# A change to a kernel

A Trainium2 kernel in raw Bass. Each change is traced through the code before it is run; then its result is given, and at the end why.

## The inputs

From the reference program:

~~~python
kernel_name = 'mk_vit_tower_d2_tok_img1024_r4_897436'
~~~

The reference program's inputs, by name, type and shape:

~~~text
x: float32 [32, 3, 96, 96]
L0_tok_W_lin: float32 [256, 768]
L0_tok_b_lin: float32 [256]
L0_tok_class_token: float32 [1, 1, 256]
L0_tok_position_embeddings: float32 [1, 37, 256]
L0_attn_cond_in_W: float32 [256, 128]
L0_attn_rot_theta: float32 [64]
L0_attn_cond_norm_w: float32 [128]
L0_attn_delta_W: float32 [128, 784]
L0_attn_qkv_ramp_logit: float32 [3, 256]
L0_attn_beta_ramp_logit: float32 [16]
L0_attn_ctrl_W: float32 [256, 1056]
L0_attn_ctrl_b: float32 [1056]
L0_attn_q_conv_w: float32 [256, 4]
L0_attn_k_conv_w: float32 [256, 4]
L0_attn_v_conv_w: float32 [256, 4]
L0_attn_out_norm_w: float32 [16]
L0_attn_out_proj_W: float32 [256, 256]
L0_attn_out_proj_b: float32 [256]
L0_ffn_w1: float32 [1024, 256]
L0_ffn_conv_w: float32 [1024, 1, 3]
L0_ffn_conv_b: float32 [1024]
L0_ffn_w2: float32 [256, 1024]
L1_attn_Wq: float32 [16, 16, 256]
L1_attn_bq: float32 [16, 16]
L1_attn_Wk: float32 [16, 16, 256]
L1_attn_bk: float32 [16, 16]
L1_attn_Wv: float32 [16, 16, 256]
L1_attn_bv: float32 [16, 16]
L1_ffn_gate_w: float32 [32, 256]
L1_ffn_gate_bias: float32 [32]
L1_ffn_w_gate: float32 [32, 128, 256]
L1_ffn_w_up: float32 [32, 128, 256]
L1_ffn_w_down: float32 [32, 256, 128]
L1_ffn_sh_gate: float32 [256, 256]
L1_ffn_sh_up: float32 [256, 256]
L1_ffn_sh_down: float32 [256, 256]
~~~

## The kernel

This version passes the check below. Parts that the changes do not touch are left out, as marked.

~~~python
from contextlib import ExitStack
import numpy as np
import concourse.bass as bass
from concourse import mybir
F32, F16, BF16 = mybir.dt.float32, mybir.dt.float16, mybir.dt.bfloat16
ALU = mybir.AluOpType
ACT = mybir.ActivationFunctionType
AX = mybir.AxisListType.X
B, S, D, H = 32, 37, 256, 16
DH = D // H
T = B * S
NP = S - 1
FK = 3 * 16 * 16 // 128
NCH = 4
BC = B // NCH
CH = BC * S
HG, HJ = 4, 4
BW = 128
# ... lines 19 to 21 left out
NT = (T + 127) // 128
TP = NT * 128
LAST = T - (NT - 1) * 128
BP = B // 2
HALF = T // 2
HT = (HALF + 127) // 128
LEAD = 6
MAGIC = 12582912.0
NEG = -1.0e30
WS = 256.0
# ... lines 32 to 40 left out
EVENTS = (
# ... lines 42 to 45 left out
    + ["wlinh", "wlinl", "xth", "xtl", "condh", "condl", "ctrlh", "ctrll", "dwh", "dwl", "wouth", "woutl", "wqkh",
       "wqkl", "gwh", "gwl"]
    + [f"ln{i}_{k}" for i in range(1, 5) for k in ("sq", "rec", "xh", "xl")]
    + ["states", "csq", "crec", "chh", "chl", "dbh", "dbl"]
    + ["conv", "post", "qksq", "qkrec", "kqh", "kql", "vh", "vl"]
# ... lines 51 to 57 stand in the diff
    place, count = {}, {"act": 0, "dve": 0, "oq": 0}
    def add(key, who):
        count[who] += 1
        place[key] = (len(place), who, count[who])
# ... lines 62 to 120 left out
            add((what, f, q), "dve" if what == "f1" else "act")
    token_max("mx2")
    for q in range(NCH):
# ... lines 124 to 145 stand in the diff
    add(("lg",), "act")
    for n in range(5):
        add(("hR", n), "act")
# ... lines 149 to 151 left out
GROUPS = [(t, min(t + 8, S)) for t in range(0, S, 8)]
QGROUPS = [3, 4]
QROWS = GROUPS[QGROUPS[0]][0]
# ... lines 155 to 166 left out
    return [(g, g + 1), (g + 1, n)] if s_ + 1 == GROUPS[g][0] and g + 1 < n else [(g, n)]
def finals(s_):
    return s_ - s_ // 8
# ... lines 170 to 176 stand in the diff
def tower(nc, a, out, probe=None):
    place = plan_tiles()
    order = list(place)
    with ExitStack() as ctx:
        def sb(name, shape, dt=F32):
            return ctx.enter_context(nc.sbuf_tensor(name, shape, dt))
        def sem(name):
            return ctx.enter_context(nc.semaphore(name))
        ev = {name: sem(name) for name in EVENTS}
        own = {e: sem("own_" + e) for e in ("act", "dve", "pool")}
        filled = {"act": sem("filled_act"), "dve": sem("filled_dve")}
        emptied = {"act": sem("emptied_act"), "dve": sem("emptied_dve"), "row": ev["bcopy"], "oq": ev["oread"]}
        psum = ctx.enter_context(nc.psum_tensor("psum", [128, 8, 512], F32))
        banks = [psum[:, i] for i in range(8)]
        router_bank = {("lg",): 7, **{("hR", n): n % 3 for n in range(5)}, **{("cT", n): 7 for n in range(3)}}
        def bank(key):
            return banks[router_bank[key] if key in router_bank else place[key][0] % 8]
        def who(key):
            return place[key][1]
        def nth(key):
            return place[key][2]
        def full(eng, key):
            eng.wait_ge(filled[who(key)], nth(key))
        hT = sb("hT", [128, 2, T])
        xh = sb("xh", [128, 2, TP], F16)
        xl = sb("xl", [128, 2, TP], F16)
        ident = sb("ident", [128, 128])
        identh = sb("identh", [128, 128], F16)
# ... lines 205 to 208 left out
        hm = sb("hm", [128, 8])
        causal = sb("causal", [128, S])
# ... lines 211 to 213 left out
        arena = sb("arena", [128, ARENA])
        def carve(at, *shape, dt=F32, parts=128):
            n = int(np.prod(shape))
            words = n if dt == F32 else (n + 1) // 2
            assert at + words <= ARENA, (at, words)
            v = arena[0:parts, at:at + words]
            if dt != F32:
                v = v.bitcast(dt)
            names = "abcde"[:len(shape)]
            return v.rearrange(f"p ({' '.join(names)}) -> p {' '.join(names)}",
                               **{k: s for k, s in zip(names[1:], shape[1:])}) if len(shape) > 1 else v
        def sm(name, i=0, rows=slice(0, 128)):
            return small[rows, SMALL[name][0] + i:SMALL[name][0] + i + 1]
        def after(eng, key):
            eng.wait_ge(emptied[who(key)], nth(key))
        def cols(q, n=CH):
            return slice(q * n, (q + 1) * n)
        def seq(v):
            return v.rearrange("p (b s) -> p b s", s=S)
# ... lines 233 to 315 left out
        ft = carve(33964, T)
        fab = carve(33964, 2, T)
# ... lines 318 to 338 stand in the diff
        sg = carve(29424, HALF)
        t1 = carve(30016, HALF)
        ah = carve(30608, 2, HALF, dt=F16)
        al = carve(31200, 2, HALF, dt=F16)
        htok = carve(31792, NT, D)
# ... lines 344 to 355 left out
        wtot = carve(LG + 3600, 2, NT)
        res = carve(LG, HT, D)
        cT = carve(38016, T, parts=32)
        gwr = carve(44060, 2, NE)
        gwh = carve(44124, 2, NE, dt=F16)
# ... lines 361 to 366 stand in the diff
        def row(s_, n=1):
            g = s_ // 8
            return bank(("R", g))[:, 64 * (s_ - 8 * g):64 * (s_ - 8 * g + n)]
        def column(eng, dst, kind, s_, t0, t1, u):
            w = t1 - t0
# ... lines 372 to 380 left out
        def moe_sp(sp):
            def weights(i, s_):
                sp.dma_start(wraw[:, s_], a["wmoe"][i, s_]).then_inc(ev[f"wraw{s_}"], 16)
# ... lines 384 to 392 stand in the diff
            sp.wait_ge(ev["comb_out"], 16)
            for s_ in range(2):
                combine(0, 1, s_)
            for s_ in range(2):
                sp.wait_ge(ev["wlo"], s_ + LEAD + 1)
                weights((LEAD + 2) // 2, s_)
            for hf in range(2):
                base = NX * hf
                if hf == 0:
                    with sp.Fori(1, (NX - LEAD - 2) // 2) as i:
                        for s_ in range(2):
                            sp.wait_ge(ev["t1"], i * 2 + (s_ + 1))
                            combine(hf, i + 1, s_)
                            sp.wait_ge(ev["wlo"], i * 2 + (s_ + LEAD + 1))
# ... lines 407 to 410 left out
                with sp.Fori(first, NX // 2 - 1) as i:
                    for s_ in range(2):
                        sp.wait_ge(ev["t1"], i * 2 + (base + s_ + 1))
                        combine(hf, i + 1, s_)
                if hf == 0:
                    for s_ in range(2):
                        sp.wait_ge(ev["t1"], NX - 1 + s_)
                        combine(1, 1, s_)
                sp.wait_ge(ev["res"], hf + 1)
                sp.dma_start(out_rows[hf * HALF:hf * HALF + 512].rearrange("(i p) d -> p i d", p=128),
                             res[:, 0:4]).then_inc(ev["stored"], 16)
                sp.dma_start(out_rows[hf * HALF + 512:(hf + 1) * HALF], res[0:HALF - 512, 4]).then_inc(
                    ev["stored"], 16)
            sp.wait_ge(ev["stored"], 64)
# ... lines 425 to 433 stand in the diff
                    low(i, s_).then_inc(ev["wlo"], 1)
        def weight_high(act, i, s_, count):
            act.wait_ge(ev[f"wraw{s_}"], count)
            act.activation(W[:, i, s_, 0], wraw[:, s_], ACT.Copy, scale=WS).then_inc(ev["whi"], 1)
            act.activation(wraw[:, s_], wraw[:, s_], ACT.Copy, scale=WS).then_inc(ev["wsc"], 1)
        def moe_act(act, link):
            full(act, ("lg",))
            act.activation(scr, bank(("lg",))[:, 0:NT * NE].rearrange("p (i e) -> p i e", e=NE), ACT.Sigmoid).then_inc(emptied["act"], 1)
            after(act, ("lg",))
            for n in range(5):
                full(act, ("hR", n))
                for ti in (2 * n, 2 * n + 1):
                    _, _, m = half_tiles(ti // HT)[ti % HT]
                    ins = act.activation(htok[0:m, ti], bank(("hR", n))[0:m, (ti % 2) * D:(ti % 2) * D + D], ACT.Copy)
                    if ti % 2:
                        ins.then_inc(emptied["act"], 1)
# ... lines 450 to 452 left out
            def turn(e2, s_, first, loop):
# ... lines 454 to 456 left out
                act.activation(sg.rearrange("p (c t) -> p c t", c=2), psum[:, GATE_UP:GATE_UP + 2, 0:CH], ACT.Silu,
                               scale=1.0 / WS).then_inc(ev["silu"], 1)
# ... lines 459 to 568 left out
        def moe_pe(pe, product):
# ... lines 570 to 610 left out
            def down(hf, i, s_, e2, start=False, stop=False):
                pe.wait_ge(ev["al"], e2 + (s_ + 1))
                for t, _, m in half_tiles(0):
                    dst = psum[0:m, ACC + t // 2, (t % 2) * D:(t % 2) * D + D]
                    lo, hi = al[:, s_, 128 * t:128 * t + m], ah[:, s_, 128 * t:128 * t + m]
# ... lines 616 to 637 left out
        def _(sp):
            def load(dst, src, name):
                sp.dma_start(dst, src).then_inc(ev[name], 16)
# ... lines 641 to 652 left out
            load(wout_raw, a["wout"], "l_wout")
            after(sp, ("A", HJ - 1, 1, len(ASPLIT) - 1))
            load(w1raw, a["w1"], "l_w1")
            load(w2raw, a["w2"], "l_w1")
            after(sp, ("f2", 1, NCH - 1))
# ... lines 658 to 663 stand in the diff
                after(sp, PROBE[probe])
                sp.dma_start(out, hT[:]).then_inc(ev["stored"], 16)
                sp.wait_ge(ev["stored"], 16)
        @block.gpsimd
        def _(pool):
            chain = [0]
            def link(ins, hold=True):
                chain[0] += 1
                ins.then_inc(own["pool"], 1)
                if hold:
                    pool.wait_ge(own["pool"], chain[0])
# ... lines 675 to 695 left out
            for r in (0, 64):
                v = causal[r:r + 64, :]
                link(pool.affine_select(out=v, in_=v, pattern=[[-1, S]], compare_op=ALU.is_ge, fill=NEG, base=0,
                                     channel_multiplier=1))
# ... lines 700 to 705 stand in the diff
            link(pool.memset(eps[:, 1:2], 1e-6))
            link(pool.iota(tpos, pattern=[[1, S]], base=0, channel_multiplier=0, allow_small_or_imprecise_dtypes=True))
            link(pool.memset(keep_mask, 1.0))
            link(pool.memset(seq(keep_mask)[:, :, 0:1], 0.0))
# ... lines 710 to 738 left out
            for i in range(FC // 2):
                for k in range(3):
# ... lines 741 to 744 left out
                    else:
                        link(ins, hold=False)
            for i, f in enumerate(SCALED):
                if i == 0:
# ... lines 749 to 757 stand in the diff
            chain = [0]
            def link(ins, hold=True):
                chain[0] += 1
                ins.then_inc(own["act"], 1)
                if hold:
                    act.wait_ge(own["act"], chain[0])
            def norm(name, split=True):
# ... lines 765 to 768 left out
                act.activation(sd, bank((name, "v"))[:, 0:CH], ACT.Sqrt, bias=eps[:, 0:1]).then_inc(emptied["act"], 1)
                for q in range(NCH):
                    after(act, (name, "r", q))
                    if split:
                        act.activation(xh[:, :, cols(q)], xc[:, :, cols(q)], ACT.Copy).then_inc(ev[name + "_xh"], 1)
            act.wait_ge(ev["l_wlin"], 16)
            act.activation(wlinh, wlin, ACT.Copy).then_inc(ev["wlinh"], 1)
            for q in range(NCH):
                act.wait_ge(ev[f"l_x{q}"], 16)
                n = BC * NP
                act.activation(xth[:, :, cols(q, n)], xraw[:, :, cols(q, n)], ACT.Copy).then_inc(ev["xth"], 1)
# ... lines 780 to 797 left out
            for c in range(2):
                for q in range(NCH):
                    full(act, ("g", c, q))
                    act.activation(gate[:, c, cols(q)], bank(("g", c, q))[:, 0:CH], ACT.Silu,
                                           bias=sm("gb", c)).then_inc(emptied["act"], 1)
# ... lines 803 to 808 left out
            for q in range(NCH):
                full(act, ("db", q))
                act.activation(dbf[:, cols(q)], bank(("db", q))[0:32, 0:CH], ACT.Identity,
                                       bias=sm("dbb", rows=slice(0, 32))).then_inc(emptied["act"], 1)
# ... lines 813 to 871 left out
            for i, g in enumerate(QGROUPS):
                t0, t1 = GROUPS[g]
# ... lines 874 to 893 left out
            for f in range(0, FC, 2):
# ... lines 895 to 897 left out
                act.activation(fy, fh[:, 0], ACT.Identity, scale=sm("fcw", 3 * f + 1),
                                        bias=sm("fcb", f)).then_inc(ev["fy"], 1)
                for q in range(NCH):
                    full(act, ("fc", f + 1, q))
                    act.activation(sil[:, f + 1, cols(q)], bank(("fc", f + 1, q))[:, 0:CH], ACT.Silu,
                                   bias=sm("fcb", f + 1)).then_inc(emptied["act"], 1)
# ... lines 904 to 913 left out
            norm("ln3")
            act.wait_ge(ev["l_wqkv"], 16)
# ... lines 916 to 952 stand in the diff
        def _(dve):
            chain = [0]
            def link(ins, hold=True):
                chain[0] += 1
                ins.then_inc(own["dve"], 1)
                if hold:
                    dve.wait_ge(own["dve"], chain[0])
            def norm(name, split=True):
                for q in range(NCH):
                    full(dve, (name, "m", q))
                    mean = bank((name, "m", q))[:, 0:CH].unsqueeze(1).to_broadcast([128, 2, CH])
                    dve.tensor_tensor(xc[:, :, cols(q)], hT[:, :, cols(q)], mean, ALU.subtract).then_inc(emptied["dve"], 1)
                    after(dve, (name, "m", q))
                after(dve, (name, "v"))
                dve.reciprocal(sd, sd).then_inc(ev[name + "_rec"], 1)
                for q in range(NCH):
                    full(dve, (name, "r", q))
                    dve.tensor_tensor(xc[:, :, cols(q)], xc[:, :, cols(q)], bank((name, "r", q))[
                        :, 0:CH].unsqueeze(1).to_broadcast([128, 2, CH]), ALU.mult).then_inc(emptied["dve"], 1)
                    if q == NCH - 1:
                        after(dve, (name, "r", q))
                for q in range(NCH if split else 0):
                    dve.wait_ge(ev[name + "_xh"], q + 1)
                    dve.tensor_tensor(xl[:, :, cols(q)], xc[:, :, cols(q)], xh[:, :, cols(q)],
                                               ALU.subtract).then_inc(ev[name + "_xl"], 1)
# ... lines 978 to 1272 left out
            for f in range(FC):
                if f in SCALED:
                    dve.wait_ge(ev["scaled"], SCALED.index(f) + 1)
# ... lines 1276 to 1279 left out
            for q in range(NCH):
                for c in range(2):
# ... lines 1282 to 1286 left out
                    dve.tensor_tensor(hT[:, c, cols(q)], hT[:, c, cols(q)], ft[:, cols(q)], ALU.add).then_inc(emptied["dve"], 1)
                    after(dve, ("f2", c, q))
            norm("ln3")
            for c in range(2):
                link(dve.tensor_scalar(hT[:, c], hT[:, c], sm("bv", c), None, ALU.add))
            dve.wait_ge(ev["wqkh"], 1)
# ... lines 1293 to 1358 stand in the diff
                    src = bank(("OT", n))[:, c * 202:c * 202 + 202].rearrange("p (b t) -> p b t", t=101)
                    dst = hT[:, c, 4 * n * S:4 * (n + 1) * S].rearrange("p (b r t) -> p r b t", r=2, t=S)
                    for r in range(2):
                        ins = dve.tensor_tensor(dst[:, r], dst[:, r], src[:, :, 64 * r:64 * r + S], ALU.add)
                        if c and r:
                            ins.then_inc(emptied["dve"], 1)
# ... lines 1365 to 1370 left out
        def _(pe):
            def fill(key):
                n = place[key][0]
                if n >= 8:
                    after(pe, order[n - 8])
                return banks[n % 8]
            def product(dst, wh, wl, mh, ml, start, stop):
                pe.matmul(dst, wh, mh, start=start, stop=False)
                pe.matmul(dst, wh, ml, start=False, stop=False)
                return pe.matmul(dst, wl, mh, start=False, stop=stop)
            def norm(name, source):
                for q in range(NCH):
                    after(pe, source(q))
                    ps = fill((name, "m", q))[:, 0:CH]
                    pe.matmul(ps, mean_ones[:], hT[:, 0, cols(q)], start=True, stop=False)
                    pe.matmul(ps, mean_ones[:], hT[:, 1, cols(q)], start=False, stop=True).then_inc(filled[who((name, "m", q))], 1)
                bk = fill((name, "v"))
                for q in range(NCH):
                    pe.wait_ge(ev[name + "_sq"], q + 1)
                    ps = bk[32 * q:32 * q + 32, 0:CH]
# ... lines 1391 to 1394 left out
                for q in range(NCH):
                    rows = slice(32 * q, 32 * q + 32)
# ... lines 1397 to 1399 left out
            for q in range(NCH):
                pe.wait_ge(ev["xtl"], q + 1)
                for c in range(2):
                    ps = fill(("tok", c, q))[:, 0:n]
# ... lines 1404 to 1411 left out
            for i in range(2):
                for q in range(NCH):
                    pe.wait_ge(ev["ln1_xl"], q + 1)
                    ps = fill(("p", i, q))[:, 0:CH]
# ... lines 1416 to 1549 left out
            def token_max(name):
                for n in range(3):
                    bk = fill((name, "t", n))
# ... lines 1553 to 1557 left out
                for kind, row in (("r", 1), ("m", 3)):
                    for n in range(3):
                        bk = fill((name, kind, n))
# ... lines 1561 to 1571 left out
            for what, f in FORDER:
                for q in range(NCH):
                    if what == "f1":
                        ps = fill(("f1", f, q))[:, 0:CH]
                        w = slice(128 * f, 128 * f + 128)
                        pe.matmul(ps, w1q[:, 0, w], xq[:, 0, cols(q)], start=True, stop=False)
                        pe.matmul(ps, w1q[:, 1, w], xq[:, 1, cols(q)], start=False, stop=True).then_inc(
# ... lines 1579 to 1582 left out
                    ps = fill(("fc", f, q))[:, 0:CH]
# ... lines 1584 to 1592 left out
            for f in range(FC):
                pe.wait_ge(ev["hq"], f + 1)
                for q in range(NCH):
                    for c in range(2):
                        ps = (fill(("f2", c, q)) if f == 0 else bank(("f2", c, q)))[:, 0:CH]
                        ins = pe.matmul(ps, w2q[:, f, 128 * c:128 * c + 128], hq[:, f, cols(q)], start=(f == 0),
                                        stop=(f == FC - 1))
                        if f == FC - 1:
# ... lines 1601 to 1610 stand in the diff
                        for k in range(2):
# ... lines 1612 to 1681 stand in the diff
            moe_pe(pe, product)
def lay_out(i):
    f = {k: np.asarray(v) for k, v in i.items()}
    chunk = lambda w, k: np.ascontiguousarray(w.reshape(k, 128, -1).transpose(1, 0, 2))
# ... lines 1686 to 1691 left out
    par = np.concatenate([np.arange(0, BW, 2), np.arange(1, BW, 2)])
    a["delta"] = np.ascontiguousarray(f["L0_attn_delta_W"][par])
    a["qkv_ramp"] = f["L0_attn_qkv_ramp_logit"].reshape(1, 3 * D)
    a["beta_ramp"] = f["L0_attn_beta_ramp_logit"].reshape(1, H)
# ... lines 1696 to 1704 stand in the diff
    dn = np.concatenate([halves(f["L1_ffn_sh_down"].T).transpose(0, 2, 1), f["L1_ffn_w_down"]])
    a["wmoe"] = np.ascontiguousarray(np.stack(gu + [dn.transpose(0, 2, 1)], 2).reshape(NX // 2, 2, 128, 3 * D))
    a["gate_w"] = chunk(f["L1_ffn_gate_w"].T, 2)
    a["gate_bias"] = f["L1_ffn_gate_bias"].reshape(1, NE)
# ... lines 1709 to 1743 left out
~~~

## The check

Each version is built for the chip and then run in the instruction-level simulator with its race detector on. The run must end, and the outputs must be finite and agree with the reference within bounds. A version can fail by a data race, a semaphore race, a deadlock, NaN or inf, wrong values, a read of memory that it has not written, or a refusal by the build. The simulator fills memory that was never written with NaN and refuses most reads of bytes that still belong to an earlier tile. The race detector takes semaphore waits and drains, with what follows from them, as order. Queue order serves between TensorE's matmuls and transposes, except in the row-tile case below; on another engine it does not order a compute instruction's write after an earlier compute instruction's read, whatever the distance. It also counts as data races, when nothing orders them, two engines on one PSUM bank and 32-partition quadrant, reads included; two matmuls from different row tiles of one tiling mode into one bank and quadrant; and two Pool instructions in which different Q7 cores both read or both write the same 16 partitions, the cores being counted from each operand's start partition. A wait on an engine's compute instruction covers its earlier compute instructions. Most reads of SBUF or PSUM bytes last written under another tensor's name are refused, padding included.

## Change 1, to the kernel above

~~~diff
--- before.py
+++ after.py
@@ -51,7 +51,9 @@
     + ["decay", "km", "rload", "u", "bcopy", "ucopy", "later", "added", "prodq", "o", "qcol", "qadded", "ocopy", "oread",
        "osq", "oms", "ors", "on", "ogh", "ogl"]
     + ["wsum", "wq", "xabs", "am1", "mx1_tok", "xq", "fy", "fconv", "sil", "fabs", "am2", "mx2_tok", "scaled", "hq", "taps"]
-    + ["pad1", "qk1h", "qk1l", "v1h", "km1", "psub", "pexp", "pth"]
+    + ["pad1", "qk1h", "v1h", "v_one"]
+    + [f"qk_out{n}" for n in range(4)] + ["vv_out", "qs0", "qs1", "v3"]
+    + ["att_s", "att_max", "att_e", "att_p", "att_hi", "att_lo", "att_t", "att_pa", "att_pb", "att_o", "att_n"]
     + ["combine", "whi", "wsc", "wlo", "gu", "silu", "t1", "a", "ah", "al", "dn", "res"]
 )
 def plan_tiles():
@@ -124,22 +126,12 @@
         for c in range(2):
             add(("f2", c, q), "dve")
     norm("ln3")
-    for i in range(2):
-        for c in range(2):
+    for c in range(2):
+        for i in (1, 0):
             for q in range(NCH):
-                add(("qk1", i, c, q), "act")
-    for n in range(8):
+                add(("qk1", i, c, q), "dve")
+    for n in range(5):
         add(("v1", n), "dve")
-    for j in range(-1, HJ):
-        for n in range(7 if j >= 0 else 0):
-            add(("PT", j, n), "dve")
-        for n in range(len(SSPLIT) if j + 1 < HJ else 0):
-            add(("S", j + 1, n), "dve")
-        if j < 0:
-            continue
-        for par in range(2):
-            for n in range(2):
-                add(("O", j, par, n), "dve")
     for n in range(8):
         add(("OT", n), "dve")
     norm("ln4")
@@ -170,7 +162,9 @@
 FORDER = [("f1", 0)] + [x for f in range(1, FC, 2) for x in
                         [("f1", f)] + ([("f1", f + 1)] if f + 1 < FC else []) + [("fc", f)]]
 SCALED = (2, 4, 6)
-SSPLIT = [3, 3, 3, 3, 3, 1]
+LOW_AT = [3, 5, 7, 9, 11, 13]
+UNITS = [(c, n) for c in range(2) for n in range(BP // 2)]
+KK = 3 * DH
 PROBE = {"s1": ("op", 1, NCH - 1), "s2": ("f2", 1, NCH - 1), "s3": ("OT", 7)}
 ASPLIT = [6, 6, 5, 5, 5, 5]
 ASTART = [sum(ASPLIT[:i]) for i in range(len(ASPLIT))]
@@ -318,21 +312,24 @@
         wqk_raw = carve(0, 3, 2, D)
         wqkh = carve(1536, 3, 2, D, dt=F16)
         wqkl = carve(2304, 3, 2, D, dt=F16)
-        qkf = carve(3072, 2, T)
-        q1h = carve(5440, 2, T, dt=F16)
-        q1l = carve(6624, 2, T, dt=F16)
-        k1h = carve(7808, 2, T, dt=F16)
-        k1l = carve(8992, 2, T, dt=F16)
-        v1h = carve(10176, B, 2, HJ, DH + 1, dt=F16)
-        v1l = carve(12352, B, 2, HJ, DH + 1, dt=F16)
-        P_ = carve(14528, 2, BP, HG, 64)
-        pth = carve(22720, 2 * BP, 101, dt=F16)
-        ptl = carve(24336, 2 * BP, 101, dt=F16)
-        pmax = carve(25952, BP * HG)
-        psum_r = carve(26016, 2 * BP)
-        km1 = carve(26048, 2, B, 2, S, dt=F16)
-        km1l = carve(28416, 2, B, 2, S, dt=F16)
-        o1 = carve(30784, BP, HG, HJ, DH)
+        q1h = carve(4608, 2, T, dt=F16)
+        q1l = carve(5792, 2, T, dt=F16)
+        k1h = carve(6976, 2, T, dt=F16)
+        k1l = carve(8160, 2, T, dt=F16)
+        vt = carve(9344, 2, NT, H, DH + 1, dt=F16)
+        qs = carve(12064, 8, T, dt=F16, parts=2 * KK)
+        ks = carve(16800, 8, 2, T, dt=F16, parts=2 * KK)
+        v3 = carve(26272, B, H, DH + 1, dt=F16, parts=3 * S)
+        o1 = carve(30624, BP, H, DH)
+        e_ = carve(34720, 3, 2 * 8, S)
+        p3 = carve(36496, 3, 2 * 8, 3, S, dt=F16)
+        pt = carve(40736, 2, 2 * 8, 101, dt=F16)
+        pmax = carve(42352, 2 * 8)
+        orec = carve(42368, 2 * 8)
+        identb = carve(44428, 128, dt=BF16)
+        causalb = carve(44492, S + 1, dt=BF16)[:, 0:S]
+        qk_dram = nc.dram_tensor("qk", [2, 2, D, T], F16).ap()
+        vv_dram = nc.dram_tensor("vv", [2, T, H * (DH + 1)], F16).ap()
         W = carve(0, NX // 2, 2, 2, 3 * D, dt=F16)
         wraw = carve(39200, 2, 3 * D)
         cb_ = carve(27648, 2, HALF)
@@ -361,6 +358,13 @@
         gwl = carve(44156, 2, NE, dt=F16)
         gbias = carve(44188, NE)
         lower = carve(44220, 8, 8)
+        PT_BANK, O_BANK = 4, 6
+        def s_banks(k):
+            return psum[:, 2 * (k % 2):2 * (k % 2) + 2, 0:8 * S]
+        def pt_bank(x):
+            return banks[PT_BANK + x][0:3 * S].bitcast(F16)[:, 0:8 * 102].rearrange("p (h t) -> p h t", t=102)[:, :, 0:101]
+        def o_bank(k):
+            return banks[O_BANK + k % 2][:, 0:16 * (DH + 1)].rearrange("p (x v) -> p x v", v=DH + 1)
         comb_dram = nc.dram_tensor("comb", [NE // 2, 2, 2, HALF], F32).ap()
         def added_by(s_, g):
             return sum(len(GROUPS) - 1 - x // 8 for x in range(s_)) + g - s_ // 8
@@ -384,9 +388,8 @@
             def combine(hf, i, s_):
                 sp.dma_start(cb_[:, s_], comb_dram[i - 1, s_, hf:hf + 1].partition_broadcast(128)).then_inc(
                     ev[f"comb{s_}"], 16)
-            for e in range(LEAD + 2):
-                if e >= 2:
-                    sp.wait_ge(ev["wlo"], e - 1)
+            for e in range(2, LEAD + 2):
+                sp.wait_ge(ev["wlo"], e - 1)
                 weights(e // 2, e % 2)
             after(sp, ("cT", 2))
             sp.dma_start(comb_dram.rearrange("i s h t -> (i s) (h t)"), cT).then_inc(ev["comb_out"], 16)
@@ -425,9 +428,6 @@
         def moe_pool(pool):
             def low(i, s_):
                 return pool.tensor_tensor(W[:, i, s_, 1], wraw[:, s_], W[:, i, s_, 0], ALU.subtract)
-            for e in range(LEAD):
-                pool.wait_ge(ev["wsc"], e + 1)
-                low(e // 2, e % 2).then_inc(ev["wlo"], 1)
             with pool.Fori(LEAD // 2, NX // 2) as i:
                 for s_ in range(2):
                     pool.wait_ge(ev["wsc"], i * 2 + (s_ + 1))
@@ -658,6 +658,31 @@
             load(wqk_raw, a["wqkv"], "l_wqkv")
             load(gwr, a["gate_w"], "l_gw")
             load(gbias, a["gate_bias"].partition_broadcast(128), "l_gw")
+            for e in range(2):
+                load(wraw[:, e], a["wmoe"][0, e], f"wraw{e}")
+            for c in range(2):
+                for i, hi, lo in ((1, k1h, k1l), (0, q1h, q1l)):
+                    after(sp, ("qk1", i, c, NCH - 1))
+                    for kind, x in enumerate((hi, lo)):
+                        load(qk_dram[i, kind, 128 * c:128 * c + 128], x[:, c], f"qk_out{2 * c + i}")
+                if c == 0:
+                    sp.wait_ge(ev["pad1"], 1)
+                for i in (1, 0):
+                    sp.wait_ge(ev[f"qk_out{2 * c + i}"], 32)
+                    for x in range(2):
+                        for n, kind in enumerate((0, 1, 0) if i else (0, 0, 1)):
+                            rows = qk_dram[i, kind].rearrange("(c p x d) t -> c x d p t", c=2, p=4, x=2)[c, x]
+                            at = slice(KK * x + DH * n, KK * x + DH * n + DH)
+                            load(ks[at, 4 * c:4 * c + 4, x] if i else qs[at, 4 * c:4 * c + 4], rows, f"qs{c}")
+            after(sp, ("v1", 4))
+            for kind in range(2):
+                load(vv_dram[kind, 0:T - LAST].rearrange("(n p) e -> p n e", p=128),
+                     vt[:, kind, 0:NT - 1].rearrange("p n h v -> p n (h v)"), "vv_out")
+                load(vv_dram[kind, T - LAST:T], vt[0:LAST, kind, NT - 1].rearrange("p h v -> p (h v)"), "vv_out")
+            sp.wait_ge(ev["vv_out"], 64)
+            for n, kind in enumerate((0, 1, 0)):
+                load(v3[S * n:S * n + S].rearrange("p b h v -> p b (h v)"),
+                     vv_dram[kind].rearrange("(b s) e -> s b e", s=S), "v3")
             if not probe:
                 moe_sp(sp)
             if probe:
@@ -700,6 +725,8 @@
             link(pool.memset(lower, 0.0))
             link(pool.affine_select(out=lower, in_=lower, pattern=[[-1, 8], [1, 8]], compare_op=ALU.is_ge, fill=1.0,
                                  base=0, channel_multiplier=0))
+            link(pool.tensor_copy(identb, ident[:]))
+            link(pool.tensor_copy(causalb, causal[:]))
             for x in (xh, xl):
                 link(pool.memset(x[:, :, T:TP], 0.0))
             link(pool.memset(eps[:, 0:1], 1e-5))
@@ -749,9 +776,18 @@
                     after(pool, ("mx2", "r", 2))
                 pool.tensor_tensor(sil[:, f], sil[:, f], rcb, ALU.mult).then_inc(ev["scaled"], 1)
             after(pool, ("f2", 1, NCH - 1))
-            link(pool.memset(P_, 0.0))
-            link(pool.memset(v1h, 1.0))
-            pool.memset(v1l, 0.0).then_inc(ev["pad1"], 1)
+            link(pool.memset(vt[:, 0], 1.0))
+            pool.memset(vt[:, 1], 0.0).then_inc(ev["v_one"], 1)
+            pool.memset(ks, 0.0).then_inc(ev["pad1"], 1)
+            for k in range(len(UNITS)):
+                pool.wait_ge(ev["att_hi"], k + 1)
+                pool.tensor_tensor(p3[0:101, k % 3, :, 2], e_[0:101, k % 3], p3[0:101, k % 3, :, 0],
+                                   ALU.subtract).then_inc(ev["att_lo"], 1)
+                if k in LOW_AT:
+                    e = LOW_AT.index(k)
+                    pool.wait_ge(ev["wsc"], e + 1)
+                    pool.tensor_tensor(W[:, e // 2, e % 2, 1], wraw[:, e % 2], W[:, e // 2, e % 2, 0],
+                                       ALU.subtract).then_inc(ev["wlo"], 1)
             moe_pool(pool)
         @block.scalar
         def _(act):
@@ -916,37 +952,35 @@
             act.activation(wqkh, wqk_raw, ACT.Copy).then_inc(ev["wqkh"], 1)
             act.wait_ge(ev["l_gw"], 32)
             act.activation(gwh, gwr, ACT.Copy).then_inc(ev["gwh"], 1)
-            for i, (name, hi) in enumerate((("bq", q1h), ("bk", k1h))):
-                for c in range(2):
-                    if 2 * i + c >= 2:
-                        act.wait_ge(ev["qk1l"], 2 * i + c - 1)
+            for c in range(2):
+                for i, name, hi in ((1, "bk", k1h), (0, "bq", q1h)):
                     for q in range(NCH):
                         full(act, ("qk1", i, c, q))
-                        act.activation(qkf[:, c, cols(q)], bank(("qk1", i, c, q))[:, 0:CH], ACT.Identity,
-                                               bias=sm(name, c)).then_inc(emptied["act"], 1)
-                        after(act, ("qk1", i, c, q))
-                    act.activation(hi[:, c], qkf[:, c], ACT.Copy).then_inc(ev["qk1h"], 1)
-            act.wait_ge(ev["pad1"], 1)
-            for n in range(8):
-                act.wait_ge(filled["dve"], nth(("v1", n)))
-                act.activation(v1h[0:101, 4 * n:4 * n + 4, :, :, 0:DH],
-                                        bank(("v1", n))[0:101, :].rearrange("p (b g j v) -> p b g j v", b=4, g=2, j=HJ),
-                                        ACT.Copy).then_inc(ev["v1h"], 1)
-            for j in range(HJ):
-                act.wait_ge(ev["psub"], j + 1)
-                pv = P_[0:101, j % 2].rearrange("p b g s -> p (b g) s")[:, :, 0:S]
-                act.activation(pv, pv, ACT.Exp, scale=DH ** -0.5).then_inc(ev["pexp"], 1)
-                for n in range(7):
-                    k = min(5, 32 - 5 * n)
-                    act.wait_ge(filled["dve"], nth(("PT", j, n)))
-                    if j and n == 0:
-                        act.wait_ge(filled["dve"], nth(("O", j - 1, 1, 1)))
-                    act.activation(pth[:, 5 * n:5 * n + k], bank(("PT", j, n))[:, 0:101 * k].rearrange(
-                        "p (i t) -> p i t", t=101), ACT.Copy).then_inc(ev["pth"], 1)
-                for x in range(2 if 2 * j < LEAD else 0):
-                    if j == 0 and x == 0:
-                        act.wait_ge(ev["qk1l"], 4)
-                    weight_high(act, j, x, 16 * (j + 1))
+                        act.activation(hi[:, c, cols(q)], bank(("qk1", i, c, q))[:, 0:CH], ACT.Identity,
+                                       bias=sm(name, c)).then_inc(ev["qk1h"], 1)
+            act.wait_ge(ev["v_one"], 1)
+            for n in range(5):
+                full(act, ("v1", n))
+                act.activation(vt[:, 0, 2 * n:2 * n + 2, :, 0:DH],
+                               bank(("v1", n)).rearrange("p (i h v) -> p i h v", i=2, h=H), ACT.Copy).then_inc(ev["v1h"], 1)
+            for k in range(len(UNITS) + 2):
+                if k < len(UNITS):
+                    act.wait_ge(ev["att_e"], k + 1)
+                    act.activation(e_[0:101, k % 3], e_[0:101, k % 3], ACT.Exp, scale=DH ** -0.5).then_inc(ev["att_p"], 1)
+                    act.wait_ge(ev["att_p"], k + 1)
+                    if k >= 3:
+                        act.wait_ge(ev["att_t"], 2 * (k - 2))
+                    act.activation(p3[0:101, k % 3, :, 0:2], e_[0:101, k % 3].unsqueeze(2).to_broadcast([101, 16, 2, S]),
+                                   ACT.Copy).then_inc(ev["att_hi"], 1)
+                    if k in LOW_AT:
+                        e = LOW_AT.index(k)
+                        weight_high(act, e // 2, e % 2, 16 * (e // 2 + 1))
+                x = k - 2
+                if x >= 0:
+                    act.wait_ge(ev["att_t"], 2 * x + 1)
+                    if x >= 2:
+                        act.wait_ge(ev["att_o"], x - 1)
+                    act.activation(pt[0:3 * S, x % 2, 0:8], pt_bank(0), ACT.Copy).then_inc(ev["att_pa"], 1)
             norm("ln4")
             moe_act(act, link)
         @block.vector
@@ -1293,66 +1327,45 @@
             dve.tensor_tensor(wqkl, wqk_raw, wqkh, ALU.subtract).then_inc(ev["wqkl"], 1)
             dve.wait_ge(ev["gwh"], 1)
             dve.tensor_tensor(gwl, gwr, gwh, ALU.subtract).then_inc(ev["gwl"], 1)
-            for i, (hi, lo) in enumerate(((q1h, q1l), (k1h, k1l))):
-                for c in range(2):
-                    dve.wait_ge(ev["qk1h"], 2 * i + c + 1)
-                    dve.tensor_tensor(lo[:, c], qkf[:, c], hi[:, c], ALU.subtract).then_inc(ev["qk1l"], 1)
-                    dve.wait_ge(ev["qk1l"], 2 * i + c + 1)
-            for n in range(8):
+            done = 0
+            for c in range(2):
+                for i, name, hi, lo in ((1, "bk", k1h, k1l), (0, "bq", q1h, q1l)):
+                    for q in range(NCH):
+                        done += 1
+                        dve.wait_ge(ev["qk1h"], done)
+                        dve.scalar_tensor_tensor(lo[:, c, cols(q)], bank(("qk1", i, c, q))[:, 0:CH], sm(name, c),
+                                                 hi[:, c, cols(q)], ALU.add, ALU.subtract).then_inc(emptied["dve"], 1)
+            for n in range(5):
                 dve.wait_ge(ev["v1h"], n + 1)
-                dve.tensor_tensor(v1l[0:101, 4 * n:4 * n + 4, :, :, 0:DH].rearrange("p b g j v -> p (b g j) v"),
-                                          bank(("v1", n))[0:101, :].rearrange("p (x v) -> p x v", v=DH),
-                                          v1h[0:101, 4 * n:4 * n + 4, :, :, 0:DH].rearrange("p b g j v -> p (b g j) v"),
-                                          ALU.subtract).then_inc(emptied["dve"], 1)
-                after(dve, ("v1", n))
-            def mask1(j):
-                if j:
-                    dve.wait_ge(filled["dve"], nth(("S", j - 1, len(SSPLIT) - 1)))
-                for c in range(2):
-                    for g_ in range(2):
-                        one = hm[:, 4 * g_ + j:4 * g_ + j + 1]
-                        link(dve.tensor_scalar(km1[:, c, :, g_, :], seq(k1h[:, c]), one, None, ALU.mult), hold=False)
-                        dve.tensor_scalar(km1l[:, c, :, g_, :], seq(k1l[:, c]), one, None, ALU.mult).then_inc(ev["km1"], 1)
-            def scores(j):
-                b0 = 0
-                for n, k in enumerate(SSPLIT):
-                    full(dve, ("S", j, n))
-                    x = P_[0:101, j % 2, b0:b0 + k].rearrange("p b g s -> p (b g) s")[:, :, 0:S]
-                    dve.tensor_tensor(x, bank(("S", j, n))[0:101, 0:148 * k].rearrange("p (x s) -> p x s", s=S),
-                                              causal[0:101].unsqueeze(1).to_broadcast([101, 4 * k, S]), ALU.add).then_inc(emptied["dve"], 1)
-                    if n == len(SSPLIT) - 1:
-                        after(dve, ("S", j, n))
-                    b0 += k
-                x = P_[0:101, j % 2].rearrange("p b g s -> p (b g) s")[:, :, 0:S]
-                link(dve.tensor_reduce(pmax[0:101], x, AX, ALU.max))
-                dve.tensor_tensor(x, x, pmax[0:101].unsqueeze(2).to_broadcast([101, BP * HG, S]),
-                                           ALU.subtract).then_inc(ev["psub"], 1)
-                dve.wait_ge(ev["psub"], j + 1)
-            mask1(0)
-            scores(0)
-            mask1(1)
-            for j in range(HJ):
-                for n in range(7):
-                    k = min(5, 32 - 5 * n)
-                    dve.wait_ge(ev["pth"], 7 * j + n + 1)
-                    dve.tensor_tensor(ptl[:, 5 * n:5 * n + k], bank(("PT", j, n))[:, 0:101 * k].rearrange(
-                        "p (i t) -> p i t", t=101), pth[:, 5 * n:5 * n + k], ALU.subtract).then_inc(emptied["dve"], 1)
-                    if n == 6:
-                        after(dve, ("PT", j, n))
-                if j + 1 < HJ:
-                    scores(j + 1)
-                if j + 2 < HJ:
-                    mask1(j + 2)
-                for par in range(2):
-                    for n in range(2):
-                        full(dve, ("O", j, par, n))
-                        bk = bank(("O", j, par, n))[0:101, 0:16 * 17].rearrange("p (b g v) -> p b g v", g=2, v=17)
-                        r = psum_r[0:101, 0:16].rearrange("p (b g) -> p b g", g=2)
-                        link(dve.reciprocal(r, bk[:, :, :, 16]))
-                        dve.tensor_tensor(o1[0:101, 8 * n:8 * n + 8].rearrange(
-                            "p b (h g) j v -> p b g h j v", g=2)[:, :, par, :, j], bk[:, :, :, 0:16],
-                            r.unsqueeze(3).to_broadcast([101, 8, 2, 16]), ALU.mult).then_inc(emptied["dve"], 1)
-                        after(dve, ("O", j, par, n))
+                dve.tensor_tensor(vt[:, 1, 2 * n:2 * n + 2, :, 0:DH],
+                                  bank(("v1", n)).rearrange("p (i h v) -> p i h v", i=2, h=H),
+                                  vt[:, 0, 2 * n:2 * n + 2, :, 0:DH], ALU.subtract).then_inc(emptied["dve"], 1)
+            for k in range(len(UNITS) + 3):
+                if k < len(UNITS):
+                    dve.wait_ge(ev["att_s"], k + 1)
+                    sc1 = s_banks(k)[0:101].rearrange("p i (h s) -> p i h s", s=S)
+                    dve.tensor_reduce(pmax[0:101].rearrange("p (i h) -> p i h", i=2), sc1, AX, ALU.max).then_inc(ev["att_max"], 1)
+                    dve.wait_ge(ev["att_max"], k + 1)
+                    if k >= 3:
+                        dve.wait_ge(ev["att_lo"], k - 2)
+                    dve.tensor_tensor(e_[0:101, k % 3].rearrange("p (i h) s -> p i h s", i=2), sc1,
+                                      pmax[0:101].rearrange("p (i h) -> p i h", i=2).unsqueeze(3).to_broadcast([101, 2, 8, S]),
+                                      ALU.subtract).then_inc(ev["att_e"], 1)
+                x = k - 2
+                if 0 <= x < len(UNITS):
+                    dve.wait_ge(ev["att_t"], 2 * x + 2)
+                    if x >= 2:
+                        dve.wait_ge(ev["att_o"], x - 1)
+                    dve.tensor_copy(pt[0:3 * S, x % 2, 8:16], pt_bank(1)).then_inc(ev["att_pb"], 1)
+                x = k - 3
+                if x >= 0:
+                    c, n = UNITS[x]
+                    dve.wait_ge(ev["att_o"], x + 1)
+                    link(dve.reciprocal(orec[0:101], o_bank(x)[0:101, :, DH]))
+                    dve.tensor_tensor(o1[0:101, 2 * n:2 * n + 2, 8 * c:8 * c + 8],
+                                      o_bank(x)[0:101, :, 0:DH].rearrange("p (i h) v -> p i h v", i=2),
+                                      orec[0:101].rearrange("p (i h) -> p i h", i=2).unsqueeze(3).to_broadcast([101, 2, 8, DH]),
+                                      ALU.mult).then_inc(ev["att_n"], 1)
             for n in range(8):
                 full(dve, ("OT", n))
                 for c in range(2):
@@ -1601,10 +1614,10 @@
                             ins.then_inc(filled[who(("f2", c, q))], 1)
             norm("ln3", lambda q: ("f2", 1, q))
             pe.wait_ge(ev["wqkl"], 1)
-            for i in range(2):
-                for c in range(2):
+            for c in range(2):
+                for i in (1, 0):
                     for q in range(NCH):
-                        if i == 0 and c == 0:
+                        if i and c == 0:
                             pe.wait_ge(ev["ln3_xl"], q + 1)
                         ps = fill(("qk1", i, c, q))[:, 0:CH]
                         w = slice(128 * c, 128 * c + 128)
@@ -1612,70 +1625,72 @@
                             ins = product(ps, wqkh[:, i, k, w], wqkl[:, i, k, w], xh[:, k, cols(q)], xl[:, k, cols(q)],
                                           k == 0, k == 1)
                         ins.then_inc(filled[who(("qk1", i, c, q))], 1)
-            for n in range(8):
+            for n in range(5):
                 bk = fill(("v1", n))
-                for i in range(4):
-                    t0 = (4 * n + i) * S
+                for t in range(2):
+                    w = slice(128 * (2 * n + t), 128 * (2 * n + t) + 128)
+                    for k in range(2):
+                        ins = product(bk[:, D * t:D * t + D], xh[:, k, w], xl[:, k, w], wqkh[:, 2, k], wqkl[:, 2, k],
+                                      k == 0, k == 1)
+                ins.then_inc(filled[who(("v1", n))], 1)
+            after(pe, ("v1", 4))
+            def scores(k):
+                c, n = UNITS[k]
+                if n == 0:
+                    pe.wait_ge(ev[f"qs{c}"], 16 * 12)
+                if k >= 2:
+                    pe.wait_ge(ev["att_e"], k - 1)
+                for i in range(2):
+                    ps = s_banks(k)[:, i]
+                    pe.matmul(ps[0:101], identb[0:101, 0:101], causalb[0:101].unsqueeze(1).to_broadcast([101, 8, S]),
+                              start=True, stop=False, skip_group_check=True)
                     for par in range(2):
-                        w = slice(128 * par, 128 * par + 128)
-                        m = 64 if par == 0 else S
-                        for k in range(2):
-                            ins = product(bk[64 * par:64 * par + m, 128 * i:128 * i + 128], xh[:, k, t0:t0 + m],
-                                          xl[:, k, t0:t0 + m], wqkh[:, 2, k, w], wqkl[:, 2, k, w], k == 0, k == 1)
-                ins.then_inc(filled[who(("v1", n))], 1)
-            pe.wait_ge(ev["qk1l"], 4)
-            def scores(j):
-                pe.wait_ge(ev["km1"], 4 * (j + 1))
-                b0 = 0
-                for n, kk in enumerate(SSPLIT):
-                    bk = fill(("S", j, n))
-                    for i in range(kk):
-                        for par in range(2):
-                            b = 2 * (b0 + i) + par
-                            m = 64 if par == 0 else S
-                            for c in range(2):
-                                ins = product(bk[64 * par:64 * par + m, 148 * i + 74 * c:148 * i + 74 * c + 74],
-                                              q1h[:, c, b * S:b * S + m], q1l[:, c, b * S:b * S + m],
-                                              km1[:, c, b].rearrange("p g s -> p (g s)"),
-                                              km1l[:, c, b].rearrange("p g s -> p (g s)"), True, True)
-                    ins.then_inc(filled[who(("S", j, n))], 1)
-                    b0 += kk
-            scores(0)
-            for j in range(HJ):
-                pe.wait_ge(ev["pexp"], j + 1)
-                for n in range(7):
-                    bk = fill(("PT", j, n))
-                    for i in range(5 * n, min(5 * n + 5, 32)):
-                        ins = pe.transpose(bk[:, 101 * (i % 5):101 * (i % 5) + 101],
-                                           P_[0:101, j % 2, i // 2, 2 * (i % 2):2 * (i % 2) + 2].rearrange(
-                                               "p g s -> p (g s)"), ident[0:101, 0:101])
-                    ins.then_inc(filled[who(("PT", j, n))], 1)
-                if j + 1 < HJ:
-                    scores(j + 1)
-                after(pe, ("PT", j, 6))
-                after(pe, ("v1", 7))
-                for par in range(2):
-                    rows = slice(64 * par, 64 * par + S)
-                    for n in range(2):
-                        bk = fill(("O", j, par, n))
-                        for bp in range(8 * n, 8 * n + 8):
-                            for bi in range(2):
-                                m = 64 if bi == 0 else S
-                                for h2 in range(2):
-                                    at = ((bp % 8) * 2 + h2) * 17
-                                    ins = product(bk[64 * bi:64 * bi + m, at:at + 17],
-                                                  pth[rows, 2 * bp + h2, 64 * bi:64 * bi + m],
-                                                  ptl[rows, 2 * bp + h2, 64 * bi:64 * bi + m],
-                                                  v1h[rows, 2 * bp + bi, h2, j], v1l[rows, 2 * bp + bi, h2, j],
-                                                  True, True)
-                        ins.then_inc(filled[who(("O", j, par, n))], 1)
-            after(pe, ("O", HJ - 1, 1, 1))
+                        t0, m = (4 * n + 2 * i + par) * S, (64, S)[par]
+                        for p in range(4):
+                            ins = pe.matmul(ps[64 * par:64 * par + m, 2 * S * p:2 * S * p + 2 * S],
+                                            qs[:, 4 * c + p, t0:t0 + m], ks[:, 4 * c + p, :, t0:t0 + S], start=False,
+                                            stop=True, skip_group_check=True)
+                ins.then_inc(ev["att_s"], 1)
+            def turn_probs(k):
+                pe.wait_ge(ev["att_lo"], k + 1)
+                if k:
+                    pe.wait_ge(ev["att_pa"], k)
+                    pe.wait_ge(ev["att_pb"], k)
+                for i in range(2):
+                    for h in range(8):
+                        ins = pe.transpose(pt_bank(i)[:, h], p3[0:101, k % 3, 8 * i + h].rearrange("p i s -> p (i s)"),
+                                           identh[0:101, 0:101])
+                    ins.then_inc(ev["att_t"], 1)
+            def mix(k):
+                c, n = UNITS[k]
+                if k == 0:
+                    pe.wait_ge(ev["v3"], 48)
+                pe.wait_ge(ev["att_pa"], k + 1)
+                pe.wait_ge(ev["att_pb"], k + 1)
+                if k >= 2:
+                    pe.wait_ge(ev["att_n"], k - 1)
+                for i in range(2):
+                    for bi in range(2):
+                        m = (64, S)[bi]
+                        for h in range(8):
+                            ins = pe.matmul(o_bank(k)[64 * bi:64 * bi + m, 8 * i + h],
+                                            pt[0:3 * S, k % 2, 8 * i + h, 64 * bi:64 * bi + m],
+                                            v3[:, 4 * n + 2 * i + bi, 8 * c + h], start=True, stop=True)
+                ins.then_inc(ev["att_o"], 1)
+            for k in range(len(UNITS) + 3):
+                if k < len(UNITS):
+                    scores(k)
+                if 0 <= k - 2 < len(UNITS):
+                    turn_probs(k - 2)
+                if k >= 3:
+                    mix(k - 3)
+            pe.wait_ge(ev["att_n"], len(UNITS))
             for n in range(8):
                 bk = fill(("OT", n))
                 for c in range(2):
                     for i in range(2):
                         ins = pe.transpose(bk[:, 202 * c + 101 * i:202 * c + 101 * i + 101],
-                                           o1[0:101, 2 * n + i].rearrange("p g j v -> p (g j v)")[
+                                           o1[0:101, 2 * n + i].rearrange("p h v -> p (h v)")[
                                                :, 128 * c:128 * c + 128], ident[0:101, 0:101])
                 ins.then_inc(filled[who(("OT", n))], 1)
             norm("ln4", lambda q: ("OT", 2 * q + 1))
@@ -1696,9 +1711,7 @@
     a["wout"] = chunk(f["L0_attn_out_proj_W"].T, 2)
     a["w1"] = chunk(f["L0_ffn_w1"].T, 2)
     a["w2"] = chunk(f["L0_ffn_w2"].T, FC)
-    wv = f["L1_attn_Wv"].reshape(HG // 2, 2, HJ * DH, D).transpose(1, 0, 2, 3).reshape(D, D)
-    a["wqkv"] = np.ascontiguousarray(np.stack([chunk(w.reshape(D, D).T, 2) for w in
-                                               (f["L1_attn_Wq"], f["L1_attn_Wk"], wv)], 1))
+    a["wqkv"] = np.ascontiguousarray(np.stack([chunk(f["L1_attn_W" + n].reshape(D, D).T, 2) for n in "qkv"], 1))
     halves = lambda w: np.stack([w[:128], w[128:]])
     gu = [np.concatenate([halves(f["L1_ffn_sh_" + n]), f["L1_ffn_w_" + n]]) for n in ("gate", "up")]
     gu = [w.transpose(0, 2, 1).reshape(NX, 2, 128, 128).transpose(0, 2, 1, 3).reshape(NX, 128, D) for w in gu]
~~~

### Trace

1. Hunks, in order.
 - EVENTS: new `att_*`, `qk_out0..3`, `qs0/1`, `vv_out`, `v3`, `v_one`.
 - Plan: `qk1` order becomes c, then i in (1,0), owner "dve"; `v1` has 5 tiles; PT, S and O tiles go.
 - Constants: `UNITS` holds 16 pairs (2 c x 8 n), KK = 48, `LOW_AT` has 6 entries.
 - Carves: new arena map, two DRAM scratch tensors.
 - Bank helpers: scores in banks 0-3, transposes in 4-5, output in 6-7.
 - SP: first two `wraw` loads move up; q/k and v go out to DRAM and return as `qs`, `ks`, `v3`.
 - Pool: `identb`, `causalb`, memsets of `vt` and `ks`, low halves of P and of six weights.
 - ACT, DVE, PE: the attention is rebuilt as a skewed pipeline.
 - Host: `wv` is no longer permuted.

2. Do the carves overlap? `vt` is 5440 fp16 = 2720 words, 9344 to 12064. `qs` ends at 16800, `ks` (9472 words) at 26272, `v3` (4352) at 30624, `o1` (4096) at 34720, `e_` (1776) at 36496, `p3` (2664) at 39160. `wraw` is 39200 to 40736, `pt` (1616) ends at 42352, `pmax` and `orec` at 42384. These are disjoint. ARENA, and what sits between 44284 and 44428, are left out.

3. W's first three i occupy words 0 to 4608, exactly the `wqk` buffers. The first `weight_high` runs at k=3 after `act.wait_ge(ev["att_e"], k + 1)`, hence after `att_s`, which follows the last v1 matmul. The removed `qk1l` wait is therefore replaced.

4. qk1: PE, ACT and DVE all run c, then (1,0), then q. ACT waits `filled["dve"]`, writes hi and increments `qk1h`; DVE waits `done` and alone increments `emptied["dve"]`. ACT and DVE read one bank, but one after the other. `xl` is awaited on the first pass, c=0, i=1. Counts agree with the plan.

5. DMA counts: each `qk_out` gets 2x16 = 32, as awaited. Each `qs{c}` gets 2 operands x 2 x 3 = 12 DMAs = 192 = `16 * 12`. `vv_out` gets 64, `v3` 48. Only full totals are awaited. `ks` is zeroed by Pool before use, closed by SP's wait on `pad1`. Rows 48x+16n cover all 96 partitions, so no NaN enters there. The q kinds (0,0,1) against the k kinds (0,1,0) give hh, hl, lh. Column 74p + 37x + s is head 2p+x, matching `(h s)`.

6. Score accumulation: the mask matmul has `start=True` over 101 rows and 296 columns, so its bits are set on all four quadrants. The later ones use `start=False` and add. The Trainium skill's PSUM page says a matmul without `first_mm` adds where the bit is set, so this is sound. All row tiles start at partition 0. NEG is finite, and rows 37 to 63 are unmasked and finite.

7. Transposes: 101 fp16 outputs are an odd count. The same page says the half-word after an odd count is zeroed; a pitch of 102 leaves that slot spare and keeps each head 4-byte aligned. Legal.

8. Slot reuse across engines. Scores k=2 waits `att_e` 1, so unit 0's subtract is done with banks 0-1. `e_` at k=3 waits `att_lo` 1, i.e. unit 0. `p3` at k=3 waits `att_t` 2, i.e. unit 0's transposes. `pt` at x=2 waits `att_o` 1. `mix(2)` waits `att_n` 1. At the end, PE waits `att_n` 16 before the OT fills. All of these close.

9. Weight chain: Pool's `wlo` e=0 at k=3 lets SP reload i=1; ACT at k=7 waits `wraw0` 32, and SP is free once the v3 loads are issued. No cycle.

10. Same-engine reuse on DVE. `pmax` is a single buffer: `tensor_reduce(pmax)` writes it, and the subtract into `e_` reads it. The read after the write is covered by `dve.wait_ge(ev["att_max"], k + 1)`. Is the next write ordered after the subtract's read? The removed code had `dve.wait_ge(ev["psub"], j + 1)` right after its subtract. The new code has no DVE wait on `att_e`.
 - k=0: `reduce(0)`, wait `att_max` 1, `subtract(0)` reads `pmax`. For x=-2 and x=-3 nothing is issued.
 - k=1: wait `att_s` 2, then `reduce(1)` writes `pmax`. `scores(1)` skips `if k >= 2`, so `att_s` 2 follows nothing from `subtract(0)`. Its other waits, `qs0` and the v1 tiles, are also earlier.
 So no wait lies between the read and the rewrite.
 - k=2: `att_s` 3 comes after `att_e` 1, which covers `subtract(0)` but not `subtract(1)`. The pair is again open.
 - Middle, k=4 onward: `link(dve.reciprocal(...))` holds in the preceding iteration after its subtract. A wait on an engine's compute instruction covers its earlier compute instructions, so those trips close.

11. Could DVE queue order close trips 0 to 2? The check states that on engines other than TensorE queue order does not order a write after an earlier read, whatever the distance. `weight_high` reads `wraw` and then rewrites it with no wait and passes, which needs an answer. There the writing instruction itself reads the same bytes in place; whether that is why it passes is not printed. `reduce(1)` does not read `pmax`, so that case does not carry over to it.

12. `orec`: in the middle trips the next `att_max` wait covers the preceding multiply. At k=16 there is no reduce. `reciprocal` for x=13 rewrites `orec` after `att_o` 14, and `mix(13)` waits only `att_n` 12, while the multiply of x=12 makes `att_n` 13. The `att_t` 30 wait does not follow it either. A second open pair, repeated at k=17 and 18.

13. Values: P kinds (hi, hi, lo) against v kinds (hi, lo, hi) and the ones column give a consistent numerator and sum. Head order is natural in `vt`, `o1` and OT, matching the unpermuted `wv`. No value fault is seen.

14. Ranking: the `pmax` rewrite at k=1 comes first and lacks ordering on every schedule; the `orec` rewrites follow in the tail. Build limits rest on ARENA, which is unseen. The forecast is that the race detector reports `reduce(1)` writing `pmax` against `subtract(0)` reading it.

Verdict before the run: it fails with a data race (chance of passing: 12 in 100).

### Result

The version failed with a data race.

~~~text
RaceCondition: Single-core race (core 0)
WRITE(arena) without proper synchronization with prior op READ(arena) which is DVE instruction #538, but this WRITE is only synchronized with DVE instructions through #537.
Prior Instruction I-2704 : DVE TensorTensor wait:S[att_max]>=1 out=[dt.float32@arena_set+34720:[[44800, 101], [1, 592]]] in=[dt.float32@psum_set:[[4096, 101], [512, 2], [1, 296]], dt.float32@arena_set+42352:[[44800, 101], [1, 16], [0, 37]]] op=AluOpType.subtract  update:S[att_e]++1
Current Instruction I-2706 : DVE TensorReduce wait:S[att_s]>=2 out=[dt.float32@arena_set+42352:[[44800, 101], [1, 16]]] in=[dt.float32@psum_set+1024:[[4096, 101], [512, 2], [37, 8], [1, 37]]] op=AluOpType.max axis=AxisListType.X  update:S[att_max]++1
~~~

## Trying a fix

Step 10 found it: I-2704, DVE #538, is `subtract(0)` reading `pmax` at word 42352; I-2706 is `reduce(1)` rewriting it, synchronized only through #537. A repair must wait on `att_e` after each subtract. Step 12's `orec` slip needs the same on `att_n`.

~~~diff
--- before.py
+++ after.py
@@ -1352,4 +1352,5 @@
                                       pmax[0:101].rearrange("p (i h) -> p i h", i=2).unsqueeze(3).to_broadcast([101, 2, 8, S]),
                                       ALU.subtract).then_inc(ev["att_e"], 1)
+                    dve.wait_ge(ev["att_e"], k + 1)
                 x = k - 2
                 if 0 <= x < len(UNITS):
@@ -1367,4 +1368,5 @@
                                       orec[0:101].rearrange("p (i h) -> p i h", i=2).unsqueeze(3).to_broadcast([101, 2, 8, DH]),
                                       ALU.mult).then_inc(ev["att_n"], 1)
+                    dve.wait_ge(ev["att_n"], x + 1)
             for n in range(8):
                 full(dve, ("OT", n))
~~~

The waits for `att_e` at `k + 1` and `att_n` at `x + 1` each follow the instruction that supplies the count, so no cycle arises, and every rewrite of `pmax` or `orec` follows its last reader, tail included. No buffer or count changes. The cross-engine reuse of `e_`, `p3`, `pt` and the banks closes on recount. The remaining risk is a hidden fault in left-out arena lines or in the numerics, which leaves a pass likely. Chance of passing: 82 in 100.

The patched version passed the check.

The run confirms that the version passes with the two waits, of which the one on `att_e` closes `pmax`; it was not run on a chip. They cure the fault. On middle trips they add order that a later wait already gave, so DVE gives up issuing its next instruction before the subtract or multiply ends. The try's "must wait on `att_e` after each subtract" is therefore too strong: for `pmax` only the subtracts of k=0, 1 and 2 lack such a later wait, and other order before the next reduce would serve as well. The change is kept whole. The `att_n` wait answers the tail of `orec`, which no run reported or tested alone.

## Why change 1 failed

The check states the deciding rule: off TensorE, queue order does not order a write after an earlier read. The old kernel also had one `pmax`, protected by `dve.wait_ge(ev["psub"], j + 1)` after its subtract. Harm on a chip is not shown here: the Trainium skill's VectorE page describes a pipeline drain and a stale read after a write, while the pair here is a write after an earlier instruction's read.

The trace in hindsight. The forecast was right, by the true cause; step 10 decided it. A false statement stands in step 3, that words 0 to 4608 are "exactly the `wqk` buffers": `wqkl` starts at 2304 and takes 768 words, so those buffers end at 3072. Step 10 omits k=3: `att_s` 4 covers only `att_e` 2, so that trip is open too. Step 11 offers an unprinted reason for `weight_high` and itself marks it as open. Step 14 leaves ARENA unseen; the program was built and simulated, so the build doubt is settled. The second open pair, `orec` in step 12, recounts correctly but no run reported it; the patched version closes it with the wait on `att_n`.

To carry over. When a loop is rebuilt as a skewed pipeline, check each reused buffer whose last reader and next writer are on one engine other than TensorE for a wait or drain that puts the write after the read, be it direct or through another engine. Include the first trips and the tail, where neighbouring waits can be absent.
